# A change to a kernel

A Trainium2 kernel in raw Bass for eight cores. Each change is traced through the code before it is run; then its result is given, and at the end why.

## The inputs

From the reference program:

~~~python
kernel_name = 'mk_sandwich_d1_jaxref_4096_957ae6'
~~~

The reference program's inputs, by name, type and shape, before any split over the cores:

~~~text
L0_attn_u: float32 [4, 4096, 4096]
L0_attn_Lambda_ri: float32 [64, 2]
L0_attn_p_ri: float32 [64, 2]
L0_attn_q_ri: float32 [64, 2]
L0_attn_Vc_ri: float32 [64, 64, 2]
L0_attn_Ct_ri: float32 [1, 64, 2]
L0_attn_Bp: float32 [64, 1]
L0_attn_D: float32 [1]
L0_attn_log_step: float32 [1]
L0_ffn_gate_qweight: int32 [512, 11008]
L0_ffn_gate_scales: float32 [32, 11008]
L0_ffn_gate_qzeros: int32 [32, 1376]
L0_ffn_gate_g_idx: int32 [4096]
L0_ffn_up_qweight: int32 [512, 11008]
L0_ffn_up_scales: float32 [32, 11008]
L0_ffn_up_qzeros: int32 [32, 1376]
L0_ffn_up_g_idx: int32 [4096]
L0_ffn_down_qweight: int32 [1376, 4096]
L0_ffn_down_scales: float32 [86, 4096]
L0_ffn_down_qzeros: int32 [86, 512]
L0_ffn_down_g_idx: int32 [11008]
~~~

## The kernel

This version passes the check below. Parts that the changes do not touch are left out, as marked.

~~~python
import numpy as np
import ml_dtypes
import concourse.bass as bass
import concourse.mybir as mybir
from concourse.bass_utils import run_bass_kernel_spmd
F32 = mybir.dt.float32
BF16 = mybir.dt.bfloat16
U16 = mybir.dt.uint16
AF = mybir.ActivationFunctionType
ALU = mybir.AluOpType
P = 128
D = 4096
TOK = 2048
NT = TOK // P
INTER = 11008
NCH = INTER // P
EPS = 1e-5
NPL = 4
NG = 8
NBANK = 5
GB = [5, 6, 3, 4]
UB = [0, 1, 2, 7]
XSB = 7
NGRP = 22
RING = 4
NMG = 8
NKB = 11
TGW = 16384
UNITS = [(mg, kb) for mg in range(NMG) for kb in range(NKB)]
REM = [(0, 0), (2, 0), (0, 1), (2, 1), (1, 0), (1, 1)]
def inter_order():
    out = []
    for c in range(NCH):
        p = np.arange(P)
        if c < 80:
            kb, r = divmod(c, 8)
            s, h = divmod(r, 2)
            out.append(1024 * kb + 8 * p + 4 * h + s)
        else:
            third, nib = REM[c - 80]
            out.append(10240 + 2 * (128 * third + p) + nib)
    return np.concatenate(out)
def build_program():
    nc = bass.Bass("TRN2", target_bir_lowering=False)
    def dram_in(name, shape, dt):
        return nc.dram_tensor(name, list(shape), dt, kind="ExternalInput")
    x_h = dram_in("x", [TOK, D], F32)
# ... lines 48 to 64 left out
    out_h = nc.dram_tensor("out", [TOK, D], F32, kind="ExternalOutput")
    x1_h = nc.dram_tensor("x1_scr", [TOK, D], F32, kind="Internal")
    kpad_h = nc.dram_tensor("kpad_scr", [4224], BF16, kind="Internal")
    zc_h = {m: nc.dram_tensor("zc_" + m, [NCH, D], U16, kind="Internal") for m in "gu"}
    zcd_h = nc.dram_tensor("zc_d", [NCH, D], U16, kind="Internal")
    hs_h = nc.dram_tensor("h_scr", [4, P, NCH, 512], BF16, kind="Internal")
    wd_h = nc.dram_tensor("wd_scr", [NMG, P, NCH, 512], BF16, kind="Internal")
    base = (nc.sbuf_base + 31) // 32 * 32
    top = nc.sbuf_top
    def sba(name, shape, dt, at):
        nbytes = int(np.prod(shape[1:])) * mybir.dt.size(dt)
        assert at % 32 == 0 and base + at + nbytes <= top, (name, at, nbytes)
        return nc.alloc_sbuf_tensor_at(name, list(shape), dt, offset=base + at)
    def run(start, end):
        cur = [start]
        def place(name, shape, dt):
            at = (cur[0] + 31) // 32 * 32
            cur[0] = at + int(np.prod(shape[1:])) * mybir.dt.size(dt)
            assert cur[0] <= end, (name, cur[0], end)
            return sba(name, shape, dt, at)
        return place
    XT = 3936
    R0 = XT + 131072
    keep = run(0, XT)
    ident = keep("ident", [P, P], BF16)
# ... lines 90 to 99 left out
    xt = sba("xt", [P, 65536], BF16, XT)
    xps = xt[:].ap[0][0]
    def xt_ap(col, dims):
        return bass.AP(xt[:].tensor, xt[:].offset + col, [[xps, P]] + dims)
    def ubf(c):
        return xt[:, 3 * TGW + c * 512 + 256:3 * TGW + c * 512 + 384]
    def uT(c):
        return xt[:, 3 * TGW + c * 512 + 384:3 * TGW + c * 512 + 512]
    pa = run(XT, XT + 32768)
    tan = pa("tan_s", [P, 2048], F32)
    dd = pa("dd", [P, 2048], F32)
# ... lines 111 to 143 left out
    toep = sba("toep", [P, D], BF16, R0)
    xb = [sba(f"xb{i}", [P, D], F32, R0 + 8192 + 16384 * i) for i in range(3)]
# ... lines 146 to 171 left out
    pbank = [nc.psum_tensor(f"pb{i}", [P, 512], F32).__enter__() for i in range(8)]
    def pbf(i):
        return pbank[i][:].bitcast(BF16)
    def colap(t, off, dims, rows=P):
        a = t[:]
        return bass.AP(a.tensor, a.offset + off, [[a.ap[0][0], rows]] + dims)
    def twice(t, n):
        return colap(t, 0, [[0, 2], [1, n]])
    sems = {}
    for nm in ["d_par", "d_tn0", "d_tn1", "d_tn2", "d_tn3", "d_tab", "d_id", "d_z", "d_zst", "d_kp", "d_t0", "d_t1", "d_t2", "d_t3",
               "d_x00", "d_x01", "d_x10", "d_x11", "d_x20", "d_x21",
               "d_x1s0", "d_x1s1",
               "d_g0", "d_g1", "d_u0", "d_u1", "d_wl", "d_h85", "d_wst", "d_hst",
               "d_hl0", "d_hl1", "d_hl2", "d_hl3",
               "d_r0", "d_r1", "d_r2", "d_r3", "d_xw0", "d_xw1", "d_xe0", "d_xe1",
               "p_a", "p_u", "p_conv", "p_xs", "p_g", "p_up", "p_d",
               "v_seq", "v_a", "v_dd", "v_vec", "v_rec", "v_z", "v_s1", "v_y", "v_s2", "v_x1", "v_s3",
               "v_wg", "v_wu", "v_wd", "v_h", "v_s4", "v_f",
               "a_seq", "a_a", "a_s1", "a_un", "a_uT", "a_r2", "a_nbx", "a_x1n", "a_xt",
               "a_silu", "a_ev", "a_f"]:
        sems[nm] = nc.alloc_semaphore(name=nm)
    for q in range(NGRP):
        sems[f"d_h{q}"] = nc.alloc_semaphore(name=f"d_h{q}")
    for tt in range(4):
        for q in range(4):
            sems[f"d_o{tt}_{q}"] = nc.alloc_semaphore(name=f"d_o{tt}_{q}")
    S = type("S", (), sems)
    d_x = [[S.d_x00, S.d_x01], [S.d_x10, S.d_x11], [S.d_x20, S.d_x21]]
    d_tn = [S.d_tn0, S.d_tn1, S.d_tn2, S.d_tn3]
    d_t = [S.d_t0, S.d_t1, S.d_t2, S.d_t3]
    d_x1s = [S.d_x1s0, S.d_x1s1]
    d_w = {"g": [S.d_g0, S.d_g1], "u": [S.d_u0, S.d_u1]}
    d_hl = [S.d_hl0, S.d_hl1, S.d_hl2, S.d_hl3]
    d_r = [S.d_r0, S.d_r1, S.d_r2, S.d_r3]
# ... lines 206 to 212 left out
    def W(eng, tag, sem, val):
        if val <= 0 or seen.get((tag, sem.name), 0) >= val:
            return
        seen[(tag, sem.name)] = val
        eng.wait_ge(sem, val)
    def n_g(t, g):
        return NG * t + NG - g
    def tg_outer(m, i):
        return (m == "g" and i == 0) or (m == "u" and i == NCH - 1)
    def n_plane(m, i, s):
        if s == NPL - 1:
            return 7 * i + 7
        return 7 * i + (4 + s if tg_outer(m, i) else 1 + s)
    def n_bank(m, i, tg):
        if tg_outer(m, i) and tg < 3:
            return 7 * i + tg + 1
        return 7 * i + 4 + tg
    def n_wgrp(M, q):
        return 25 * M + (25 if q == NGRP - 1 else q + 1)
    def n_obank(M, tt):
        return 25 * M + 22 + tt
    def extra(i):
        return 1 <= i <= 6
    def units_by(i):
        return min(len(UNITS), i + 1 + min(i, 6))
    blk = nc.Block().__enter__()
    @blk.sync
    def _(sy):
        sy.dma_start(out=ssm[:], in_=sp_h.ap()).then_inc(S.d_par, 16)
        sy.dma_start(out=vct[:], in_=vct_h.ap()).then_inc(S.d_par, 16)
        sy.dma_start(out=bp[:], in_=bp_h.ap()).then_inc(S.d_par, 16)
        for p in range(4):
            sy.dma_start(out=tan[0:64, 512 * p:512 * p + 512],
                         in_=bass.AP(tan_h, 512 * p, [[0, 64], [1, 512]])
                         ).then_inc(d_tn[p], 16)
        sy.dma_start(out=tab128[:], in_=tab128_h.ap()).then_inc(S.d_tab, 16)
        sy.dma_start(out=tab32[:], in_=tab32_h.ap()).then_inc(S.d_tab, 16)
        sy.dma_start(out=ident[:], in_=idb_h.ap()).then_inc(S.d_id, 16)
        sy.dma_start(out=bass.AP(kpad_h, 0, [[P, 1], [1, P]]),
                     in_=zero_h.ap()).then_inc(S.d_kp, 16)
        def load_x(t):
            for h in range(2):
                sy.dma_start(out=xb[t % 3][:, 2048 * h:2048 * h + 2048],
                             in_=bass.AP(x_h, t * P * D + 2048 * h, [[D, P], [1, 2048]])
                             ).then_inc(d_x[t % 3][h], 16)
        load_x(0)
        for m in "gu":
            sy.dma_start(out=zs[m][:], in_=zq_h[m].ap()).then_inc(S.d_z, 16)
        sy.dma_start(out=zsd[:], in_=zqd_h.ap()).then_inc(S.d_z, 16)
        load_x(1)
        sy.wait_ge(S.v_a, 5)
        sy.dma_start(out=bass.AP(kpad_h, P, [[P, 32], [1, P]]),
                     in_=ktb[:]).then_inc(S.d_kp, 16)
        sy.wait_ge(S.d_kp, 32)
        for k in range(4):
            sy.dma_start(out=toep[:, 1024 * k:1024 * k + 1024],
                         in_=bass.AP(kpad_h, 1 + 1024 * k, [[1, P], [1, 1024]])
                         ).then_inc(d_t[k], 16)
        load_x(2)
        def store_x1(t, h):
            sy.wait_ge(S.v_x1, 4 * t + 2 * h + 2)
            sy.dma_start(out=bass.AP(x1_h, t * P * D + 2048 * h, [[D, P], [1, 2048]]),
                         in_=xb[t % 3][:, 2048 * h:2048 * h + 2048]
                         ).then_inc(d_x1s[h], 16)
        def load_w(m, i):
            W(sy, "sy", v_w[m], NPL * (i - 1))
            ds = d_w[m][i % 2]
            sy.dma_start(out=qw[m][i % 2][:],
                         in_=bass.AP(qw_h[m], i * P * 1024, [[1024, P], [1, 1024]])
                         ).then_inc(ds, 16)
            sy.dma_start(out=sc[m][i % 2][:],
                         in_=bass.AP(sc_h[m], i * D, [[512, 8], [0, 16], [1, 512]])
                         ).then_inc(ds, 16)
            sy.dma_start(out=zz[m][i % 2][:],
                         in_=bass.AP(zc_h[m], i * D, [[512, 8], [0, 16], [1, 512]])
                         ).then_inc(ds, 16)
        sy.wait_ge(S.v_z, 3)
        for m in "gu":
            sy.dma_start(out=bass.AP(zc_h[m], 0, [[32, P], [D, NCH], [1, 32]]),
                         in_=zu[m][:]).then_inc(S.d_zst, 16)
        sy.dma_start(out=bass.AP(zcd_h, 0, [[2752, P], [1, 2752]]),
                     in_=zud[:]).then_inc(S.d_zst, 16)
        for m_ in range(NT):
            store_x1(m_, 0)
            store_x1(m_, 1)
            if m_ + 3 < NT:
                for h in range(2):
                    sy.wait_ge(d_x1s[h], 16 * (m_ + 1))
                sy.wait_ge(S.a_x1n, 4 * m_ + 4)
                load_x(m_ + 3)
            if m_ == NT - 3:
                sy.wait_ge(S.d_zst, 48)
                for h in range(2):
                    sy.wait_ge(d_x1s[h], 16 * (m_ + 1))
                sy.wait_ge(S.a_x1n, 4 * m_ + 4)
                load_w("g", 0)
            if m_ == NT - 2:
                for h in range(2):
                    sy.wait_ge(d_x1s[h], 16 * (m_ + 1))
                sy.wait_ge(S.a_x1n, 4 * m_ + 4)
                load_w("u", 0)
        for h in range(2):
            sy.wait_ge(d_x1s[h], 16 * NT)
        sy.wait_ge(S.a_x1n, 4 * NT)
        def load_unit(u):
            mg, kb = UNITS[u]
            sy.dma_start(out=qd[:], in_=bass.AP(qd_h, (mg * NKB + kb) * P * 1024,
                                                [[1024, P], [1, 1024]])
                         ).then_inc(S.d_wl, 16)
            if kb < 10:
                at = 8 * kb * D + 512 * mg
                sy.dma_start(out=sd[:, 0:512],
                             in_=bass.AP(sd_h, at, [[D, 8], [0, 16], [1, 512]])
                             ).then_inc(S.d_wl, 16)
                sy.dma_start(out=zd[:, 0:512],
                             in_=bass.AP(zcd_h, at, [[D, 8], [0, 16], [1, 512]])
                             ).then_inc(S.d_wl, 16)
                return
            for k, third in enumerate((0, 2, 1)):
                at = (80 + 2 * third) * D + 512 * mg
                sy.dma_start(out=sd[:, 512 * k:512 * k + 512],
                             in_=bass.AP(sd_h, at, [[D, 2], [0, 64], [1, 512]])
                             ).then_inc(S.d_wl, 16)
                sy.dma_start(out=zd[:, 512 * k:512 * k + 512],
                             in_=bass.AP(zcd_h, at, [[D, 2], [0, 64], [1, 512]])
                             ).then_inc(S.d_wl, 16)
        def store_unit(u):
            mg, kb = UNITS[u]
            n = 8 if kb < 10 else 6
            sy.wait_ge(S.v_wd, NPL * (u + 1))
            sy.dma_start(out=bass.AP(wd_h, mg * P * NCH * 512 + 8 * kb * 512,
                                     [[NCH * 512, P], [1, 512 * n]]),
                         in_=wdo[:, 0:512 * n]).then_inc(S.d_wst, 16)
        def store_h(i):
            sy.wait_ge(S.v_h, 4 * i + 4)
            sy.dma_start(out=bass.AP(hs_h, 512 * i, [[NCH * 512, P], [P * NCH * 512, 4], [1, 512]]),
                         in_=hT[:].rearrange("p (a b) -> p a b", a=4)).then_inc(S.d_hst, 16)
        def load_ring(n):
            M, q = divmod(n, NGRP)
            if n >= RING:
                W(sy, "sy", S.p_d, n_wgrp((n - RING) // NGRP, (n - RING) % NGRP))
            wide = min(4, NCH - 4 * q) * 512
            sy.dma_start(out=ring[n % RING][:, 0:wide],
                         in_=bass.AP(wd_h, (M % NMG) * P * NCH * 512 + q * 2048,
                                     [[NCH * 512, P], [1, wide]])
                         ).then_inc(d_r[n % RING], 16)
        def load_h(b, q):
            wide = min(4, NCH - 4 * q) * 512
            sy.dma_start(out=hb[:, q * 2048:q * 2048 + wide],
                         in_=bass.AP(hs_h, b * P * NCH * 512 + q * 2048,
                                     [[NCH * 512, P], [1, wide]])
                         ).then_inc(d_h[q], 16)
# ... lines 365 to 386 left out
        sy.dma_start(out=hb[:, 512 * (NCH - 2):512 * (NCH - 1)],
                     in_=bass.AP(hs_h, 512 * (NCH - 2), [[NCH * 512, P], [1, 512]])
                     ).then_inc(d_h[NGRP - 1], 16)
        for tg in range(4):
# ... lines 391 to 407 left out
                    nh += 1
    @blk.gpsimd
    def _(g):
        for h in range(2):
            g.wait_ge(d_x1s[h], 16 * NT)
        g.wait_ge(S.p_up, 7 * NCH)
        g.wait_ge(S.v_h, 4 * NCH)
        g.wait_ge(S.d_wst, 16 * len(UNITS))
        def load_xrow(j, q):
            g.dma_start(out=xrow[j % 2][:, 1024 * q:1024 * q + 1024],
                        in_=bass.AP(x1_h, j * P * D + 1024 * q, [[D, P], [1, 1024]])
                        ).then_inc(d_xw[j % 2], 16)
        def store_out(j, q):
            g.wait_ge(S.v_f, 2 * j + q // 2 + 1)
            g.dma_start(out=bass.AP(out_h, j * P * D + 1024 * q, [[D, P], [1, 1024]]),
                        in_=orow[j % 4][:, 1024 * q:1024 * q + 1024]
                        ).then_inc(d_o[j % 4][q], 16)
        for tt in range(2):
            for q in range(4):
                g.wait_ge(S.p_d, n_wgrp(1, 8 * tt + 2 * q + 1))
                load_xrow(tt, q)
        for b in range(3):
            for tt in range(2):
                g.wait_ge(S.v_f, 2 * (4 * b + tt) + 2)
                for q in range(4):
                    g.wait_ge(S.p_d, n_wgrp(NMG * (b + 1), 8 * tt + 2 * q + 1))
                    load_xrow(4 * b + tt + 2, q)
                    if q == 3:
                        store_out(4 * b + tt, 0)
            for q in range(4):
                for tt in range(2 if q == 0 else 0, 4):
                    if q > 0:
                        g.wait_ge(S.p_d, n_wgrp(NMG * (b + 1) + q, 3 + 4 * tt))
                    store_out(4 * b + tt, q)
            for tt in range(2):
                for q in range(4):
                    g.wait_ge(S.p_d, n_wgrp(NMG * (b + 1) + 4, 8 * tt + 2 * q + 1))
                    load_xrow(4 * b + 4 + tt, q)
        for k in range(2):
            for q in range(4):
                g.wait_ge(S.p_d, n_wgrp(4 * NMG - 1, 3 + 4 * k + q))
                g.dma_start(out=xlast[k][:, 1024 * q:1024 * q + 1024],
                            in_=bass.AP(x1_h, (14 + k) * P * D + 1024 * q, [[D, P], [1, 1024]])
                            ).then_inc(d_xe[k], 16)
        for tt in range(4):
            for q in range(4):
                store_out(12 + tt, q)
        for tt in range(4):
            for q in range(4):
                g.wait_ge(d_o[tt][q], 64)
    @blk.scalar
    def _(sc_):
        seq = 0
        for p in range(4):
            sc_.dma_start(out=tan[64:128, 512 * p:512 * p + 512],
                          in_=bass.AP(tan_h, 2048 + 512 * p, [[0, 64], [1, 512]])
                          ).then_inc(d_tn[p], 16)
        sc_.wait_ge(S.d_par, 48)
        sc_.activation(out=step[:], in_=ssm[:, 10:11], func=AF.Exp).then_inc(S.a_a, 1)
        for p in range(4):
            sc_.wait_ge(S.v_dd, p + 1)
            sc_.activation(out=den[:, 512 * p:512 * p + 512], in_=dd[:, 512 * p:512 * p + 512],
                           func=AF.Square).then_inc(S.a_a, 1)
        def norm_u(t):
            nonlocal seq
            sc_.wait_ge(S.v_s1, t + 1)
            sc_.activation(out=r1[:, t:t + 1], in_=mv1[:, 2 * t + 1:2 * t + 2], func=AF.Ln,
                           bias=eps_t[:, 0:1]).then_inc(S.a_seq, 1)
            seq += 1
            sc_.wait_ge(S.a_seq, seq)
            sc_.activation(out=r1[:, t:t + 1], in_=r1[:, t:t + 1], func=AF.Exp,
                           scale=-0.5).then_inc(S.a_seq, 1)
            seq += 1
            sc_.wait_ge(S.a_seq, seq)
            sc_.mul(b1[:, t:t + 1], nm1[:, t:t + 1], r1[:, t:t + 1]).then_inc(S.a_seq, 1)
            seq += 1
            sc_.mul(s1[:, t:t + 1], ssm[:, 11:12], r1[:, t:t + 1]).then_inc(S.a_s1, 1)
            sc_.wait_ge(S.a_seq, seq)
            W(sc_, "a", S.p_u, NG * t)
            for h in (1, 0):
                sc_.activation(out=xt_ap(3 * TGW + 383 + 8192 * h, [[512, 16], [-1, 128]]),
                               in_=xb[t % 3][:, 2048 * h:2048 * h + 2048].rearrange(
                                   "p (a b) -> p a b", a=16),
                               func=AF.Identity, scale=r1[:, t:t + 1],
                               bias=b1[:, t:t + 1]).then_inc(S.a_un, 1)
        def copy_u(t, g):
            W(sc_, "a", S.p_u, n_g(t, g))
            if t > 0:
                W(sc_, "a", S.p_conv, n_g(t - 1, g))
            sc_.activation(out=xt_ap(3 * TGW + 4 * g * 512 + 384, [[512, 4], [1, 128]]),
                           in_=pbf(5 + g % 2)[:, 0:512].rearrange("p (a b) -> p a b", a=4),
                           func=AF.Identity).then_inc(S.a_uT, 1)
        def copy_x(t, s):
            sc_.wait_ge(S.p_xs, 4 * t + s + 1)
            W(sc_, "a", S.d_zst, 48)
            if t == NT - 2:
                W(sc_, "a", S.p_u, NG * NT)
            if t == NT - 1:
                W(sc_, "a", S.p_conv, NG * NT)
            sc_.activation(out=xt_ap((t // 4) * TGW + s * 512 + (t % 4) * 128,
                                     [[2048, 8], [1, 128]]),
                           in_=pbf(XSB).rearrange("p (a b) -> p a b", a=8),
                           func=AF.Identity).then_inc(S.a_xt, 1)
        def scale_y(t):
            nonlocal seq
            sc_.wait_ge(S.v_s2, t + 1)
            sc_.activation(out=r2[:, t:t + 1], in_=mv2[:, 2 * t + 1:2 * t + 2], func=AF.Ln,
                           bias=eps_t[:, 0:1]).then_inc(S.a_seq, 1)
            seq += 1
            sc_.wait_ge(S.a_seq, seq)
            sc_.activation(out=r2[:, t:t + 1], in_=r2[:, t:t + 1], func=AF.Exp,
                           scale=-0.5).then_inc(S.a_r2, 1)
            sc_.wait_ge(S.a_r2, t + 1)
            sc_.mul(nbx[:, t:t + 1], nm2[:, t:t + 1], r2[:, t:t + 1]).then_inc(S.a_nbx, 1)
        def norm_x1(t):
            nonlocal seq
            sc_.wait_ge(S.v_s3, t + 1)
            sc_.activation(out=r3[:, t:t + 1], in_=mv3[:, 2 * t + 1:2 * t + 2], func=AF.Ln,
                           bias=eps_t[:, 0:1]).then_inc(S.a_seq, 1)
            seq += 1
            sc_.wait_ge(S.a_seq, seq)
            sc_.activation(out=r3[:, t:t + 1], in_=r3[:, t:t + 1], func=AF.Exp,
                           scale=-0.5).then_inc(S.a_seq, 1)
            seq += 1
            sc_.wait_ge(S.a_seq, seq)
            sc_.mul(b3[:, t:t + 1], nm3[:, t:t + 1], r3[:, t:t + 1]).then_inc(S.a_seq, 1)
            seq += 1
            sc_.wait_ge(S.a_seq, seq)
        def part_x1(t, q):
            W(sc_, "a", S.p_xs, 4 * t + q - 1)
            sc_.activation(out=x1n[q % 2][:], in_=xb[t % 3][:, 1024 * q:1024 * q + 1024],
                           func=AF.Identity, scale=r3[:, t:t + 1],
                           bias=b3[:, t:t + 1]).then_inc(S.a_x1n, 1)
        norm_u(0)
        for g in range(NG - 1, -1, -1):
            copy_u(0, g)
        for t in range(NT + 1):
            if t >= 1:
                scale_y(t - 1)
            if t + 1 < NT:
                norm_u(t + 1)
            more = t + 1 < NT
            if more:
                copy_u(t + 1, 7)
                copy_u(t + 1, 6)
            if t >= 1:
                norm_x1(t - 1)
                part_x1(t - 1, 0)
                part_x1(t - 1, 1)
            if more:
                copy_u(t + 1, 5)
                copy_u(t + 1, 4)
            if t >= 1:
                copy_x(t - 1, 0)
                part_x1(t - 1, 2)
            if more:
                copy_u(t + 1, 3)
            if t >= 1:
                copy_x(t - 1, 1)
                part_x1(t - 1, 3)
            if more:
                copy_u(t + 1, 2)
            if t >= 1:
                copy_x(t - 1, 2)
            if more:
                copy_u(t + 1, 1)
            if t >= 1:
                copy_x(t - 1, 3)
            if more:
                copy_u(t + 1, 0)
        for i in range(NCH):
            for tg in range(4):
                sc_.wait_ge(S.p_g, n_bank("g", i, tg))
                W(sc_, "a", S.v_h, 4 * (i - 1) + tg + 1)
                sc_.activation(out=silu[tg][:], in_=pbank[GB[tg]][:],
                               func=AF.Silu).then_inc(S.a_silu, 1)
        for b in range(4):
            for mg in range(NMG):
                M = b * NMG + mg
                banks = GB if M % 2 == 0 else UB
                for tt in range(4):
                    sc_.wait_ge(S.p_d, n_obank(M, tt))
                    if M == 0:
                        W(sc_, "a", S.p_up, 7 * NCH)
# ... lines 592 to 595 left out
                    sc_.activation(out=orow[tt][:, 512 * mg:512 * mg + 512],
                                   in_=pbank[banks[tt]][:],
                                   func=AF.Identity).then_inc(S.a_ev, 1)
            for tt in range(4):
                j = 4 * b + tt
                sc_.wait_ge(S.v_s4, j + 1)
                sc_.activation(out=r4[:, j:j + 1], in_=mv4[:, 2 * j + 1:2 * j + 2], func=AF.Ln,
                               bias=eps_t[:, 0:1]).then_inc(S.a_seq, 1)
                seq += 1
                sc_.wait_ge(S.a_seq, seq)
                sc_.activation(out=r4[:, j:j + 1], in_=r4[:, j:j + 1], func=AF.Exp,
                               scale=-0.5).then_inc(S.a_seq, 1)
                seq += 1
                sc_.wait_ge(S.a_seq, seq)
                W(sc_, "a", S.a_nbx, j + 1)
                sc_.activation(out=c4[:, j:j + 1], in_=nm4[:, j:j + 1], func=AF.Identity,
                               scale=r4[:, j:j + 1], bias=nbx[:, j:j + 1]).then_inc(S.a_seq, 1)
                seq += 1
                sc_.wait_ge(S.a_seq, seq)
                for h in range(2):
                    half = orow[tt][:, 2048 * h:2048 * h + 2048]
# ... lines 617 to 619 left out
    def _(v):
        seq = 0
        def self_tick(inst):
            nonlocal seq
            inst.then_inc(S.v_seq, 1)
            seq += 1
        self_tick(v.memset(eps_t[:], EPS))
        self_tick(v.memset(vr2[:], 0.0))
        self_tick(v.memset(vd2[:], 0.0))
        v.wait_ge(S.a_a, 1)
        self_tick(v.tensor_scalar(out=sig[:], in0=step[:], scalar1=0.5, scalar2=None, op0=ALU.mult))
        self_tick(v.tensor_scalar(out=nsig[:], in0=step[:], scalar1=-0.5, scalar2=None, op0=ALU.mult))
# ... lines 632 to 649 left out
        def p22(i):
            return colap(pr4[i], 0, [[2, 2], [1, 2]])
# ... lines 652 to 670 left out
        def stats_x(t):
            for h in range(2):
                v.wait_ge(d_x[t % 3][h], 16 * (t // 3 + 1))
                for k in range(4 * h, 4 * h + 4):
                    self_tick(v.bn_stats(out=st1[t % 2][:, 6 * k:6 * k + 6],
                                         in_=xb[t % 3][:, 512 * k:512 * k + 512]))
            v.wait_ge(S.v_seq, seq)
            self_tick(v.bn_aggr(out=mv1[:, 2 * t:2 * t + 2], in_=st1[t % 2][:]))
            v.wait_ge(S.v_seq, seq)
            v.tensor_scalar(out=nm1[:, t:t + 1], in0=mv1[:, 2 * t:2 * t + 1], scalar1=-1.0,
                            scalar2=None, op0=ALU.mult).then_inc(S.v_s1, 1)
# ... lines 682 to 694 left out
        def kc(k):
            return colap(kk, k, [[8, 32]])
# ... lines 697 to 766 left out
        def stats_y(t):
            v.wait_ge(S.v_seq, seq)
            self_tick(v.bn_aggr(out=mv2[:, 2 * t:2 * t + 2], in_=st2[t % 2][:]))
            v.wait_ge(S.v_seq, seq)
            v.tensor_scalar(out=nm2[:, t:t + 1], in0=mv2[:, 2 * t:2 * t + 1], scalar1=-1.0,
                            scalar2=None, op0=ALU.mult).then_inc(S.v_s2, 1)
# ... lines 773 to 789 left out
        def take_y(t):
            v.wait_ge(S.a_s1, t + 1)
            for g in range(NG - 1, -1, -1):
                n = n_g(t, g)
                cut = yb[:, 512 * g:512 * g + 512]
                v.wait_ge(S.p_conv, n)
                v.scalar_tensor_tensor(out=cut, in0=xb[t % 3][:, 512 * g:512 * g + 512],
                                       scalar=s1[:, t:t + 1],
                                       in1=pbank[(n - 1) % NBANK][:],
                                       op0=ALU.mult, op1=ALU.add).then_inc(S.v_y, 1)
                v.wait_ge(S.v_y, n)
                self_tick(v.bn_stats(out=st2[t % 2][:, 6 * g:6 * g + 6], in_=cut))
        def pair(t, at=0):
            return t[:, at:at + 1024].rearrange("p (a b) -> p a b", a=2)
        def unpack(out, src, s):
            self_tick(v.tensor_scalar(out=out, in0=src, scalar1=4 * s, scalar2=15,
                                      op0=ALU.logical_shift_right, op1=ALU.bitwise_and))
# ... lines 807 to 865 left out
        def make_h(i):
            if i > 0:
                v.wait_ge(S.d_hst, 16 * i)
            for tg in range(4):
                v.wait_ge(S.a_silu, 4 * i + tg + 1)
                v.wait_ge(S.p_up, n_bank("u", i, tg))
                v.tensor_tensor(out=hT[:, 512 * tg:512 * tg + 512], in0=silu[tg][:],
                                in1=pbank[UB[tg]][:], op=ALU.mult).then_inc(S.v_h, 1)
# ... lines 874 to 897 left out
        for b in range(4):
            for mg in range(NMG):
                M = b * NMG + mg
# ... lines 901 to 926 left out
    def _(te):
        te.wait_ge(S.d_par, 48)
        te.matmul(pbank[1][:, 0:1], vct[:, 0:P], bp[:], start=True, stop=True)
        te.matmul(pbank[1][:, 1:2], vct[:, P:2 * P], bp[:], start=True,
                  stop=True).then_inc(S.p_a, 1)
        te.wait_ge(S.v_vec, 2)
        for p in range(4):
            te.wait_ge(S.v_rec, p + 1)
            for l0 in range(4 * p, 4 * p + 4):
                o = pbank[0][:, 16 * l0:16 * l0 + 16]
                te.matmul(o, rr[:, P * l0:P * l0 + P], vr2[:], start=True, stop=False)
                inst = te.matmul(o, dr[:, P * l0:P * l0 + P], vd2[:], start=False, stop=True)
        inst.then_inc(S.p_a, 1)
        te.wait_ge(S.d_tab, 32)
        te.wait_ge(S.v_a, 3)
        te.matmul(pbank[2][0:32, 0:256], aa[0][:], tab128[:, 32:288], start=True, stop=False)
        te.matmul(pbank[2][0:32, 0:256], aa[1][:], tab128[:, 288:544], start=False,
                  stop=True).then_inc(S.p_a, 1)
        te.wait_ge(S.v_a, 4)
        for k, gk in enumerate((0, 1, 2, 2)):
            inst = te.matmul(pbank[3][0:32, 0:P], tab32[:, 32 * gk:32 * gk + 32],
                             m12[:, P * k:P * k + P], start=(k == 0), stop=(k == 3))
        inst.then_inc(S.p_a, 1)
        te.wait_ge(S.d_id, 16)
        def turn_u(t, g):
            W(te, "p", S.a_un, 2 * t + (1 if g >= 4 else 2))
            W(te, "p", S.a_uT, n_g(t, g) - 2)
            for k in range(4):
                inst = te.transpose(pbf(5 + g % 2)[:, P * k:P * k + P], ubf(4 * g + k), ident[:])
            inst.then_inc(S.p_u, 1)
        def turn_x(t, s):
            W(te, "p", S.a_x1n, 4 * t + s + 1)
            W(te, "p", S.a_xt, 4 * t + s)
            for k in range(8):
                at = 4 * (k % 2) + k // 2
                inst = te.transpose(pbf(XSB)[:, P * k:P * k + P],
                                    x1n[s % 2][:, at:at + 1017:8], ident[:])
            inst.then_inc(S.p_xs, 1)
        def conv(t, g):
            n = n_g(t, g)
            bank = pbank[(n - 1) % NBANK]
            W(te, "p", S.v_y, n - NBANK)
            for c in range(4 * g - 1, -1, -1):
                W(te, "p", S.a_uT, n_g(t, c // 4))
                for k in range((4 * g - c + 3) // 8 + 1):
                    W(te, "p", d_t[k], 16)
                te.matmul(bank[:], uT(c), toep[:, P * (4 * g - c):P * (4 * g - c) + 512],
                          start=(c == 4 * g - 1), stop=False)
            for k in range(4):
                W(te, "p", S.a_uT, n_g(t, g))
                inst = te.matmul(bank[:, P * k:512], uT(4 * g + k), toep[:, 0:512 - P * k],
                                 start=(g == 0 and k == 0), stop=(k == 3))
            inst.then_inc(S.p_conv, 1)
        for g in range(NG - 1, -1, -1):
            turn_u(0, g)
        for t in range(NT):
            more = t + 1 < NT
            conv(t, 7)
            conv(t, 6)
            if more:
                turn_u(t + 1, 7)
            conv(t, 5)
            if more:
                turn_u(t + 1, 6)
            conv(t, 4)
            if more:
                turn_u(t + 1, 5)
            for g in (3, 2, 1, 0):
                conv(t, g)
                if more and g > 0:
                    turn_u(t + 1, g + 1)
                if t >= 1 and g > 0:
                    turn_x(t - 1, 3 - g)
            if more:
                turn_u(t + 1, 1)
            if t >= 1:
                turn_x(t - 1, 3)
            if more:
                turn_u(t + 1, 0)
        def mm(m, i, s, c, tg):
            bank = pbank[(GB if m == "g" else UB)[tg]]
            return te.matmul(bank[:], wt[m][:, P * c:P * c + P],
                             xt[:, TGW * tg + 512 * c:TGW * tg + 512 * c + 512],
                             start=(c == 0), stop=(c == 31))
        def product(m, i):
            free, gone = (S.a_silu, 4 * (i - 1)) if m == "g" else (S.v_h, 4 * (i - 1))
            for c in range(32):
                W(te, "p", v_w[m], NPL * i + c // 8 + 1)
                for tg in range(4):
                    if c == 0 and i > 0:
                        W(te, "p", free, gone + tg + 1)
                    inst = mm(m, i, c // 8, c, tg)
                    if c == 31 or (c % 8 == 7 and tg == 3):
                        inst.then_inc(p_c[m], 1)
        def product_by_bank(m, i, tg):
            if i > 0:
                W(te, "p", S.a_silu if m == "g" else S.v_h, 4 * (i - 1) + tg + 1)
            for c in range(32):
                W(te, "p", v_w[m], NPL * i + c // 8 + 1)
                inst = mm(m, i, c // 8, c, tg)
                if c == 31 or (c % 8 == 7 and tg == 3):
                    inst.then_inc(p_c[m], 1)
        te.wait_ge(S.v_y, NG * NT)
        for tg in range(3):
            te.wait_ge(S.a_xt, 16 * tg + 16)
            product_by_bank("g", 0, tg)
        for s in range(4):
            turn_x(NT - 1, s)
        te.wait_ge(S.a_xt, 64)
        product_by_bank("g", 0, 3)
        product("u", 0)
# ... lines 1038 to 1041 left out
        for tg in range(4):
            product_by_bank("u", NCH - 1, tg)
        n = 0
        for b in range(4):
            for mg in range(NMG):
                M = b * NMG + mg
# ... lines 1048 to 1101 left out
_NC_CACHE = {}
def layout_gate(qweight, scales, qzeros, order):
    q = np.ascontiguousarray(qweight[:, order]).view(np.uint16)
    q = q.reshape(4, P, NCH, P, 2).transpose(2, 1, 4, 0, 3)
    s = scales[:, order].reshape(4, 8, NCH, P).transpose(2, 1, 0, 3)
    main = np.ascontiguousarray(qzeros[:, 0:1280]).view(np.uint16)
    main = main.reshape(4, 8, 10, 4, 32, 2).transpose(1, 0, 3, 2, 5, 4).reshape(P, 20, 32)
    tail = np.ascontiguousarray(qzeros[:, 1280:1376]).view(np.uint8)
    tail = tail.reshape(4, 8, 3, 4, 32).transpose(1, 0, 3, 2, 4).reshape(P, 3, 32)
    tail = tail[:, [0, 2, 1], :].astype(np.uint16)
    z = np.concatenate([main, tail], axis=1)
    return (np.ascontiguousarray(q).reshape(NCH, P, 1024),
            np.ascontiguousarray(s).reshape(NCH, D), np.ascontiguousarray(z).reshape(P, 736))
def layout_down(qweight, qzeros):
    main = np.ascontiguousarray(qweight[0:1280]).view(np.uint16)
    main = main.reshape(10, P, NMG, 512, 2).transpose(2, 0, 1, 4, 3)
    tail = np.ascontiguousarray(qweight[1280:1376]).view(np.uint8).reshape(96, D, 4)
    tail = np.ascontiguousarray(tail.transpose(0, 2, 1)).reshape(3, P, NMG, 512)
    low = np.ascontiguousarray(np.stack([tail[0], tail[1]], axis=-1)).view(np.uint16)[..., 0]
    high = tail[2].astype(np.uint16)
    tail = np.stack([low, high], axis=2).transpose(1, 0, 2, 3)[:, None]
    q = np.concatenate([main, tail], axis=1)
    z = np.ascontiguousarray(qzeros).view(np.uint16)
    return np.ascontiguousarray(q).reshape(NMG, NKB, P, 1024), z.reshape(P, 688)
# ... lines 1126 to 1132 left out
    def arr(name, dt, shape):
        return np.ascontiguousarray(np.asarray(inputs[name]).reshape(shape), dt)
# ... lines 1135 to 1167 left out
~~~

## The check

Each version is built for the chip and then run in the instruction-level simulator with its race detector on. The run must end, and the outputs must be finite and agree with the reference within bounds. A version can fail by a data race, a semaphore race, a deadlock, NaN or inf, wrong values, a read of memory that it has not written, or a refusal by the build. The simulator fills memory that was never written with NaN and refuses most reads of bytes that still belong to an earlier tile. The race detector takes semaphore waits and drains, with what follows from them, as order. Queue order serves between TensorE's matmuls and transposes, except in the row-tile case below; on another engine it does not order a compute instruction's write after an earlier compute instruction's read, whatever the distance. It also counts as data races, when nothing orders them, two engines on one PSUM bank and 32-partition quadrant, reads included; two matmuls from different row tiles of one tiling mode into one bank and quadrant; and two Pool instructions in which different Q7 cores both read or both write the same 16 partitions, the cores being counted from each operand's start partition. A wait on an engine's compute instruction covers its earlier compute instructions. Most reads of SBUF or PSUM bytes last written under another tensor's name are refused, padding included.

## Change 1, to the kernel above

~~~diff
--- before.py
+++ after.py
@@ -17,10 +17,12 @@
 EPS = 1e-5
 NPL = 4
 NG = 8
-NBANK = 5
+NBANK = 7
 GB = [5, 6, 3, 4]
 UB = [0, 1, 2, 7]
 XSB = 7
+PIECE = [(24, 32), (16, 24), (8, 16), (4, 8), (0, 4)]
+PIECE_OF = [next(p for p, (lo, hi) in enumerate(PIECE) if lo <= c < hi) for c in range(32)]
 NGRP = 22
 RING = 4
 NMG = 8
@@ -101,10 +103,13 @@
     xps = xt[:].ap[0][0]
     def xt_ap(col, dims):
         return bass.AP(xt[:].tensor, xt[:].offset + col, [[xps, P]] + dims)
-    def ubf(c):
-        return xt[:, 3 * TGW + c * 512 + 256:3 * TGW + c * 512 + 384]
+    UB0, UT0 = 3 * TGW + 2 * D, 3 * TGW + 3 * D
     def uT(c):
-        return xt[:, 3 * TGW + c * 512 + 384:3 * TGW + c * 512 + 512]
+        return xt[:, UT0 + P * c:UT0 + P * c + P]
+    def x1T(tg, c):
+        if tg < 3:
+            return xt[:, TGW * tg + 512 * c:TGW * tg + 512 * c + 512]
+        return xt_ap(3 * TGW + P * c, [[D, 4], [1, P]])
     pa = run(XT, XT + 32768)
     tan = pa("tan_s", [P, 2048], F32)
     dd = pa("dd", [P, 2048], F32)
@@ -178,16 +183,17 @@
     def twice(t, n):
         return colap(t, 0, [[0, 2], [1, n]])
     sems = {}
-    for nm in ["d_par", "d_tn0", "d_tn1", "d_tn2", "d_tn3", "d_tab", "d_id", "d_z", "d_zst", "d_kp", "d_t0", "d_t1", "d_t2", "d_t3",
+    for nm in ["d_par", "d_tn0", "d_tn1", "d_tn2", "d_tn3", "d_tab", "d_z", "d_zst", "d_kp", "d_t0", "d_t1", "d_t2", "d_t3",
                "d_x00", "d_x01", "d_x10", "d_x11", "d_x20", "d_x21",
-               "d_x1s0", "d_x1s1",
+               "d_s00", "d_s01", "d_s10", "d_s11", "d_s20", "d_s21",
                "d_g0", "d_g1", "d_u0", "d_u1", "d_wl", "d_h85", "d_wst", "d_hst",
                "d_hl0", "d_hl1", "d_hl2", "d_hl3",
                "d_r0", "d_r1", "d_r2", "d_r3", "d_xw0", "d_xw1", "d_xe0", "d_xe1",
-               "p_a", "p_u", "p_conv", "p_xs", "p_g", "p_up", "p_d",
+               "d_ut0", "d_ut1", "d_ut2", "d_ut3", "d_ut4", "d_id",
+               "p_a", "p_conv", "p_xs", "p_g", "p_up", "p_d",
                "v_seq", "v_a", "v_dd", "v_vec", "v_rec", "v_z", "v_s1", "v_y", "v_s2", "v_x1", "v_s3",
                "v_wg", "v_wu", "v_wd", "v_h", "v_s4", "v_f",
-               "a_seq", "a_a", "a_s1", "a_un", "a_uT", "a_r2", "a_nbx", "a_x1n", "a_xt",
+               "a_seq", "a_a", "a_s1", "a_un", "a_r2", "a_nbx", "a_x1n", "a_xt",
                "a_silu", "a_ev", "a_f"]:
         sems[nm] = nc.alloc_semaphore(name=nm)
     for q in range(NGRP):
@@ -199,7 +205,8 @@
     d_x = [[S.d_x00, S.d_x01], [S.d_x10, S.d_x11], [S.d_x20, S.d_x21]]
     d_tn = [S.d_tn0, S.d_tn1, S.d_tn2, S.d_tn3]
     d_t = [S.d_t0, S.d_t1, S.d_t2, S.d_t3]
-    d_x1s = [S.d_x1s0, S.d_x1s1]
+    d_ut = [S.d_ut0, S.d_ut1, S.d_ut2, S.d_ut3, S.d_ut4]
+    d_x1s = [[S.d_s00, S.d_s01], [S.d_s10, S.d_s11], [S.d_s20, S.d_s21]]
     d_w = {"g": [S.d_g0, S.d_g1], "u": [S.d_u0, S.d_u1]}
     d_hl = [S.d_hl0, S.d_hl1, S.d_hl2, S.d_hl3]
     d_r = [S.d_r0, S.d_r1, S.d_r2, S.d_r3]
@@ -250,16 +257,18 @@
         sy.dma_start(out=ident[:], in_=idb_h.ap()).then_inc(S.d_id, 16)
         sy.dma_start(out=bass.AP(kpad_h, 0, [[P, 1], [1, P]]),
                      in_=zero_h.ap()).then_inc(S.d_kp, 16)
-        def load_x(t):
-            for h in range(2):
-                sy.dma_start(out=xb[t % 3][:, 2048 * h:2048 * h + 2048],
-                             in_=bass.AP(x_h, t * P * D + 2048 * h, [[D, P], [1, 2048]])
-                             ).then_inc(d_x[t % 3][h], 16)
-        load_x(0)
         for m in "gu":
             sy.dma_start(out=zs[m][:], in_=zq_h[m].ap()).then_inc(S.d_z, 16)
         sy.dma_start(out=zsd[:], in_=zqd_h.ap()).then_inc(S.d_z, 16)
-        load_x(1)
+        def turn_u(t, p):
+            lo, hi = PIECE[p]
+            W(sy, "sy", S.a_un, 2 * t + (1 if lo >= 16 else 2))
+            W(sy, "sy", S.p_conv, n_g(t - 1, lo // 4))
+            sy.dma_start(out=xt_ap(UT0 + P * lo, [[P, hi - lo], [1, P]]),
+                         in_=xt[:, UB0 + P * lo:UB0 + P * hi],
+                         transpose=True).then_inc(d_ut[p], 16)
+        for p in range(5):
+            turn_u(0, p)
         sy.wait_ge(S.v_a, 5)
         sy.dma_start(out=bass.AP(kpad_h, P, [[P, 32], [1, P]]),
                      in_=ktb[:]).then_inc(S.d_kp, 16)
@@ -268,12 +277,6 @@
             sy.dma_start(out=toep[:, 1024 * k:1024 * k + 1024],
                          in_=bass.AP(kpad_h, 1 + 1024 * k, [[1, P], [1, 1024]])
                          ).then_inc(d_t[k], 16)
-        load_x(2)
-        def store_x1(t, h):
-            sy.wait_ge(S.v_x1, 4 * t + 2 * h + 2)
-            sy.dma_start(out=bass.AP(x1_h, t * P * D + 2048 * h, [[D, P], [1, 2048]]),
-                         in_=xb[t % 3][:, 2048 * h:2048 * h + 2048]
-                         ).then_inc(d_x1s[h], 16)
         def load_w(m, i):
             W(sy, "sy", v_w[m], NPL * (i - 1))
             ds = d_w[m][i % 2]
@@ -292,27 +295,19 @@
                          in_=zu[m][:]).then_inc(S.d_zst, 16)
         sy.dma_start(out=bass.AP(zcd_h, 0, [[2752, P], [1, 2752]]),
                      in_=zud[:]).then_inc(S.d_zst, 16)
-        for m_ in range(NT):
-            store_x1(m_, 0)
-            store_x1(m_, 1)
-            if m_ + 3 < NT:
+        for t in range(NT):
+            if t == NT - 1:
                 for h in range(2):
-                    sy.wait_ge(d_x1s[h], 16 * (m_ + 1))
-                sy.wait_ge(S.a_x1n, 4 * m_ + 4)
-                load_x(m_ + 3)
-            if m_ == NT - 3:
-                sy.wait_ge(S.d_zst, 48)
-                for h in range(2):
-                    sy.wait_ge(d_x1s[h], 16 * (m_ + 1))
-                sy.wait_ge(S.a_x1n, 4 * m_ + 4)
+                    sy.wait_ge(d_x1s[1][h], 16 * 5)
                 load_w("g", 0)
-            if m_ == NT - 2:
-                for h in range(2):
-                    sy.wait_ge(d_x1s[h], 16 * (m_ + 1))
-                sy.wait_ge(S.a_x1n, 4 * m_ + 4)
-                load_w("u", 0)
+            if t + 1 < NT:
+                for p in range(5):
+                    turn_u(t + 1, p)
         for h in range(2):
-            sy.wait_ge(d_x1s[h], 16 * NT)
+            sy.wait_ge(d_x1s[2][h], 16 * 5)
+        load_w("u", 0)
+        for h in range(2):
+            sy.wait_ge(d_x1s[0][h], 16 * 6)
         sy.wait_ge(S.a_x1n, 4 * NT)
         def load_unit(u):
             mg, kb = UNITS[u]
@@ -408,8 +403,33 @@
                     nh += 1
     @blk.gpsimd
     def _(g):
+        def load_x(t):
+            for h in range(2):
+                g.dma_start(out=xb[t % 3][:, 2048 * h:2048 * h + 2048],
+                            in_=bass.AP(x_h, t * P * D + 2048 * h, [[D, P], [1, 2048]])
+                            ).then_inc(d_x[t % 3][h], 16)
+        def store_x1(t, h):
+            g.wait_ge(S.v_x1, 4 * t + 2 * h + 2)
+            g.dma_start(out=bass.AP(x1_h, t * P * D + 2048 * h, [[D, P], [1, 2048]]),
+                        in_=xb[t % 3][:, 2048 * h:2048 * h + 2048]
+                        ).then_inc(d_x1s[t % 3][h], 16)
+        g.wait_ge(d_tn[3], 32)
+        load_x(0)
+        load_x(1)
+        for t in range(NT):
+            if t == 0:
+                g.wait_ge(d_t[3], 16)
+                load_x(2)
+            store_x1(t, 0)
+            store_x1(t, 1)
+            if t + 3 < NT:
+                for h in range(2):
+                    g.wait_ge(d_x1s[t % 3][h], 16 * (t // 3 + 1))
+                g.wait_ge(S.a_x1n, 4 * t + 4)
+                load_x(t + 3)
         for h in range(2):
-            g.wait_ge(d_x1s[h], 16 * NT)
+            for k in range(3):
+                g.wait_ge(d_x1s[k][h], 16 * (6 if k == 0 else 5))
         g.wait_ge(S.p_up, 7 * NCH)
         g.wait_ge(S.v_h, 4 * NCH)
         g.wait_ge(S.d_wst, 16 * len(UNITS))
@@ -483,31 +503,14 @@
             seq += 1
             sc_.mul(s1[:, t:t + 1], ssm[:, 11:12], r1[:, t:t + 1]).then_inc(S.a_s1, 1)
             sc_.wait_ge(S.a_seq, seq)
-            W(sc_, "a", S.p_u, NG * t)
+            for p in range(5):
+                W(sc_, "a", d_ut[p], 16 * t)
             for h in (1, 0):
-                sc_.activation(out=xt_ap(3 * TGW + 383 + 8192 * h, [[512, 16], [-1, 128]]),
+                sc_.activation(out=xt_ap(UB0 + P - 1 + 2048 * h, [[P, 16], [-1, P]]),
                                in_=xb[t % 3][:, 2048 * h:2048 * h + 2048].rearrange(
                                    "p (a b) -> p a b", a=16),
                                func=AF.Identity, scale=r1[:, t:t + 1],
                                bias=b1[:, t:t + 1]).then_inc(S.a_un, 1)
-        def copy_u(t, g):
-            W(sc_, "a", S.p_u, n_g(t, g))
-            if t > 0:
-                W(sc_, "a", S.p_conv, n_g(t - 1, g))
-            sc_.activation(out=xt_ap(3 * TGW + 4 * g * 512 + 384, [[512, 4], [1, 128]]),
-                           in_=pbf(5 + g % 2)[:, 0:512].rearrange("p (a b) -> p a b", a=4),
-                           func=AF.Identity).then_inc(S.a_uT, 1)
-        def copy_x(t, s):
-            sc_.wait_ge(S.p_xs, 4 * t + s + 1)
-            W(sc_, "a", S.d_zst, 48)
-            if t == NT - 2:
-                W(sc_, "a", S.p_u, NG * NT)
-            if t == NT - 1:
-                W(sc_, "a", S.p_conv, NG * NT)
-            sc_.activation(out=xt_ap((t // 4) * TGW + s * 512 + (t % 4) * 128,
-                                     [[2048, 8], [1, 128]]),
-                           in_=pbf(XSB).rearrange("p (a b) -> p a b", a=8),
-                           func=AF.Identity).then_inc(S.a_xt, 1)
         def scale_y(t):
             nonlocal seq
             sc_.wait_ge(S.v_s2, t + 1)
@@ -533,48 +536,41 @@
             sc_.mul(b3[:, t:t + 1], nm3[:, t:t + 1], r3[:, t:t + 1]).then_inc(S.a_seq, 1)
             seq += 1
             sc_.wait_ge(S.a_seq, seq)
+        def copy_x(t, s):
+            sc_.wait_ge(S.p_xs, 4 * t + s + 1)
+            W(sc_, "a", S.d_zst, 48)
+            if t == NT - 2:
+                for p in range(5):
+                    W(sc_, "a", d_ut[p], 16 * NT)
+            if t == NT - 1:
+                W(sc_, "a", S.p_conv, NG * NT)
+            if t < 12:
+                to = xt_ap((t // 4) * TGW + s * 512 + (t % 4) * P, [[2048, 8], [1, P]])
+            else:
+                to = xt_ap(3 * TGW + (t % 4) * D + s * P, [[512, 8], [1, P]])
+            sc_.activation(out=to, in_=pbf(XSB).rearrange("p (a b) -> p a b", a=8),
+                           func=AF.Identity).then_inc(S.a_xt, 1)
         def part_x1(t, q):
             W(sc_, "a", S.p_xs, 4 * t + q - 1)
             sc_.activation(out=x1n[q % 2][:], in_=xb[t % 3][:, 1024 * q:1024 * q + 1024],
                            func=AF.Identity, scale=r3[:, t:t + 1],
                            bias=b3[:, t:t + 1]).then_inc(S.a_x1n, 1)
         norm_u(0)
-        for g in range(NG - 1, -1, -1):
-            copy_u(0, g)
         for t in range(NT + 1):
             if t >= 1:
                 scale_y(t - 1)
             if t + 1 < NT:
                 norm_u(t + 1)
-            more = t + 1 < NT
-            if more:
-                copy_u(t + 1, 7)
-                copy_u(t + 1, 6)
             if t >= 1:
                 norm_x1(t - 1)
                 part_x1(t - 1, 0)
                 part_x1(t - 1, 1)
-            if more:
-                copy_u(t + 1, 5)
-                copy_u(t + 1, 4)
-            if t >= 1:
                 copy_x(t - 1, 0)
                 part_x1(t - 1, 2)
-            if more:
-                copy_u(t + 1, 3)
-            if t >= 1:
                 copy_x(t - 1, 1)
                 part_x1(t - 1, 3)
-            if more:
-                copy_u(t + 1, 2)
-            if t >= 1:
                 copy_x(t - 1, 2)
-            if more:
-                copy_u(t + 1, 1)
-            if t >= 1:
                 copy_x(t - 1, 3)
-            if more:
-                copy_u(t + 1, 0)
         for i in range(NCH):
             for tg in range(4):
                 sc_.wait_ge(S.p_g, n_bank("g", i, tg))
@@ -948,12 +944,6 @@
                              m12[:, P * k:P * k + P], start=(k == 0), stop=(k == 3))
         inst.then_inc(S.p_a, 1)
         te.wait_ge(S.d_id, 16)
-        def turn_u(t, g):
-            W(te, "p", S.a_un, 2 * t + (1 if g >= 4 else 2))
-            W(te, "p", S.a_uT, n_g(t, g) - 2)
-            for k in range(4):
-                inst = te.transpose(pbf(5 + g % 2)[:, P * k:P * k + P], ubf(4 * g + k), ident[:])
-            inst.then_inc(S.p_u, 1)
         def turn_x(t, s):
             W(te, "p", S.a_x1n, 4 * t + s + 1)
             W(te, "p", S.a_xt, 4 * t + s)
@@ -966,47 +956,32 @@
             n = n_g(t, g)
             bank = pbank[(n - 1) % NBANK]
             W(te, "p", S.v_y, n - NBANK)
-            for c in range(4 * g - 1, -1, -1):
-                W(te, "p", S.a_uT, n_g(t, c // 4))
+            full = [c for c in range(4 * g - 1, -1, -1) if c >= 4 or g == 1]
+            last = [c for c in range(3, -1, -1) if g > 1]
+            def whole(c, start=False, stop=False):
+                W(te, "p", d_ut[PIECE_OF[c]], 16 * (t + 1))
                 for k in range((4 * g - c + 3) // 8 + 1):
                     W(te, "p", d_t[k], 16)
-                te.matmul(bank[:], uT(c), toep[:, P * (4 * g - c):P * (4 * g - c) + 512],
-                          start=(c == 4 * g - 1), stop=False)
+                return te.matmul(bank[:], uT(c), toep[:, P * (4 * g - c):P * (4 * g - c) + 512],
+                                 start=start, stop=stop)
+            for c in full:
+                whole(c, start=(c == 4 * g - 1))
             for k in range(4):
-                W(te, "p", S.a_uT, n_g(t, g))
+                W(te, "p", d_ut[PIECE_OF[4 * g + k]], 16 * (t + 1))
                 inst = te.matmul(bank[:, P * k:512], uT(4 * g + k), toep[:, 0:512 - P * k],
-                                 start=(g == 0 and k == 0), stop=(k == 3))
+                                 start=(g == 0 and k == 0), stop=(k == 3 and not last))
+            for c in last:
+                inst = whole(c, stop=(c == 0))
             inst.then_inc(S.p_conv, 1)
-        for g in range(NG - 1, -1, -1):
-            turn_u(0, g)
         for t in range(NT):
-            more = t + 1 < NT
-            conv(t, 7)
-            conv(t, 6)
-            if more:
-                turn_u(t + 1, 7)
-            conv(t, 5)
-            if more:
-                turn_u(t + 1, 6)
-            conv(t, 4)
-            if more:
-                turn_u(t + 1, 5)
-            for g in (3, 2, 1, 0):
+            for g in range(NG - 1, -1, -1):
                 conv(t, g)
-                if more and g > 0:
-                    turn_u(t + 1, g + 1)
-                if t >= 1 and g > 0:
+                if t >= 1 and g < 4:
                     turn_x(t - 1, 3 - g)
-            if more:
-                turn_u(t + 1, 1)
-            if t >= 1:
-                turn_x(t - 1, 3)
-            if more:
-                turn_u(t + 1, 0)
         def mm(m, i, s, c, tg):
             bank = pbank[(GB if m == "g" else UB)[tg]]
             return te.matmul(bank[:], wt[m][:, P * c:P * c + P],
-                             xt[:, TGW * tg + 512 * c:TGW * tg + 512 * c + 512],
+                             x1T(tg, c),
                              start=(c == 0), stop=(c == 31))
         def product(m, i):
             free, gone = (S.a_silu, 4 * (i - 1)) if m == "g" else (S.v_h, 4 * (i - 1))
~~~

### Trace

1. The diff in order.
   - `NBANK` goes 5 to 7; `PIECE` and `PIECE_OF` are added.
   - Flipped u (`UB0`) and transposed u (`UT0`) become contiguous areas in the last quarter of `xt`; `x1T` gives that quarter a new layout.
   - Semaphores: `p_u`, `a_uT` and two `d_x1s` go; five `d_ut` and six `d_x1s[t % 3][h]` come.
   - Sync: x loads and x1 stores leave, DMA transposes `turn_u` come, and the waits around `load_w("g", 0)` and `load_w("u", 0)` change.
   - Pool: takes `load_x` and `store_x1`.
   - ACT: `copy_u` goes, `norm_u` waits on `d_ut`, and `copy_x` gets a new address for t >= 12.
   - PE: `turn_u` goes, `conv` is reordered, and `mm` reads `x1T`.

2. Layout. The last quarter has 16384 columns: tile 12 at 0, 13 at 4096, 14 at 8192 (`UB0`), 15 at 12288 (`UT0`). `copy_x` writes column `(t % 4) * D + s * P + 512 * k`, which is chunk c = s + 4k at P*c. `x1T(3, c)` reads `3 * TGW + P * c` with `[[D, 4], [1, P]]`. These agree.
   Does tile 14 overwrite flipped u still needed? It waits for all five `d_ut` at 256, the last transposes. Tile 15 waits `p_conv` 128, the last convolution. Both close.

3. Flip. `xt_ap(UB0 + P - 1 + 2048 * h, [[P, 16], [-1, P]])` ends at column UB0 + 4095 for h = 1, block 15. h = 1 goes first, so `a_un` 2t+1 means blocks 16 to 31. `turn_u` waits 2t+1 for lo = 24 and 16, and 2t+2 below. This matches.

4. Could `turn_u(t, p)` overwrite uT while `conv(t-1)` reads it? `conv(t-1, g)` reads c up to 4g+3, so the last reader of a piece is g = lo // 4. For t = 1: lo 24 waits n_g(0, 6) = 2, lo 16 waits 4, lo 8 waits 6, lo 4 waits 7, lo 0 waits 8. For t = 15 the last wait is n_g(14, 0) = 120. For t = 0 every value is at most 0 and is skipped. Closed.
   The reverse side: `norm_u(t)` waits all `d_ut` at 16t before it rewrites the flipped area, so each `d_ut` has one DMA in flight.

5. Are the transposes legal? They are 2-byte data, SBUF to SBUF, issued from SP, with 128 partitions. `XT` = 3936 and every column offset in bytes are multiples of 32. All come from one stream, so the Trainium skill's warning about two transposing streams does not apply. Whether the builder takes the `[128, blocks, 128]` output form is not settled by the printed lines.

6. `conv`. For g = 7, `full` is c = 27 down to 4, starting at c = 27; then come the four diagonal matmuls, then c = 3 to 0 with stop at c = 0. For g = 1, `full` is 3 to 0 and `last` is empty, so stop is at k = 3. For g = 0 start is at k = 0 over all 512 columns. The largest Toeplitz slice ends at 28 * 128 + 512 = 4096. One `p_conv` is raised per call. Piece waits use 16(t+1). Sound.

7. Banks. Conv uses banks 0 to 6 and `XSB` is 7. With `v_y` at n - 7, conv number 8 returns to bank 0 after `take_y` number 1, which reads `(n - 1) % NBANK`. Gate matmuls into 5, 6, 3, 4 start after `v_y` 128. Bank 7 is used by u only after `a_xt` 64. Setup banks 0 to 3 precede `v_a` 5, hence the Toeplitz load, hence the first conv. Closed.

8. Deadlock at the start? Pool waits `d_tn[3]` 32, and both halves are issued without a wait on Pool. `load_x(0)` feeds `stats_x(0)`, then `norm_u(0)`, then `turn_u(0)`, then Sync goes on to `v_a` 5. `load_x(2)` waits `d_t[3]`, which follows. The printed lines show no cycle, though Vector's call order is left out.
   Middle trip t = 5: ACT's `norm_u(6)` waits `d_ut` 96, which needs `p_conv` 40. PE reaches that with `turn_x(3, s)` served by ACT's trip 4. No cycle.

9. Pool's `load_x(t + 3)` waits its own x1 stores and `a_x1n` 4t + 4, so the ACT reads of that `xb` slot are covered. Store semaphore counts: slot 0 has tiles 0, 3, ..., 15, which is 6; slots 1 and 2 have 5 each. The constants 6 and 5 agree.

10. Sync's weight loads. The old code placed `load_w("g", 0)` behind the stores of tile 13 and `sy.wait_ge(S.a_x1n, 4 * m_ + 4)` = 56, and `load_w("u", 0)` behind the stores of tile 14 and `a_x1n` = 60. The new code keeps only `d_x1s[1][h]` 80 and `d_x1s[2][h]` 80. The buffer addresses `qw`, `sc`, `zz` are left out. The retained store waits single out slot 1 for g and slot 2 for u, the `xb` slots of tiles 13 and 14, so the load buffers evidently lie over them.

11. Is the ACT read of tile 13 still covered for g? Sync passed `p_conv` 120, that is conv(14, 0). PE ran `turn_x(13, 2)` before it, which waited `a_x1n` 55. So `part_x1(13, 0..2)` are covered, while `part_x1(13, 3)`, reading columns 3072 to 4095 of `xb[1]`, is not. Whether the g buffers touch that quarter cannot be read off.

12. Is tile 14 covered for u? `part_x1(14, q)` reads `xb[2][:, 1024 * q:1024 * q + 1024]`, all four quarters. ACT runs it in trip 15, after `norm_x1(14)` and its `v_s3` 15. Sync's last waits are `a_un` 32 (`norm_u(15)`, in ACT's trip 14), `p_conv` 120 (before PE's `turn_x(14, 0)`), and `d_x1s[2]` 80.
   Could the store carry the order? `store_x1(14, h)` waits only `v_x1` 58 and 60, and the store reads the same bytes ACT reads. Those marks come from writing x1, which must precede the statistics behind `v_s3`, and so precede `part_x1(14)`. They cannot report ACT's later reads. Pool's last `a_x1n` wait is at t = 12, value 52.
   `sy.wait_ge(S.a_x1n, 4 * NT)` stands after `load_w("u", 0)`, too late. So the u load writes `xb[2]` bytes with nothing ordering it after ACT's reads, wherever in the slot the buffers lie.

13. Forecast. Transposes, layout, banks and conv order hold. The removed `a_x1n` 60 wait leaves the `load_w("u", 0)` DMA writes against the ACT reads in `part_x1(14, q)`, unordered on every schedule; the g load may add another against `part_x1(13, 3)`. The detector should report a data race. What remains uncertain is the left-out addresses of the weight buffers and the builder's view of the transpose operand.

Verdict before the run: it fails with a data race (chance of passing: 12 in 100).

### Result

The version failed with a data race.

~~~text
RaceCondition: Single-core race (core 0)
WRITE(zz_g0_141) without proper synchronization with prior op READ(xb1_122) which is Activation instruction #299, but this WRITE is only synchronized with Activation instructions through #298. The current op is SDMA packets on HWDGE queue of SP (qSPDynamicHW) engines 0,1,2,3,4,5,6,7 (#104 on engine 0).
Prior Instruction I-4334 : ACT Activation out=[dt.bfloat16@x1n1_126_set:[[1024, 128], [1, 1024]]] in=[dt.float32@xb1_122_set+3072:[[4096, 128], [1, 1024]], dt.float32@b3_61_set+13:[[16, 128], [1, 1]], dt.float32@r3_56_set+13:[[16, 128], [1, 1]], 0] func=ActivationFunctionType.Identity  update:S[a_x1n]++1
Current Instruction I-382 :  SP DMACopy out=[dt.uint16@zz_g0_141_set:[[512, 128], [1, 1], [1, 512]]] in=[dt.uint16@zc_g_set:[[512, 8], [0, 16], [1, 512]]] queue=qSPDynamicHW mode=Copy oob_is_err=True cce_op=AluOpType.bypass single_packet=False ant_dge_precooked=False  update:S[d_g0]+=16
~~~

## Trying a fix

Step 11 found this fault: I-4334 is `part_x1(13, 3)`, reading `xb1` from column 3072, and I-382 is the `zz_g0` write in `load_w("g", 0)`. Sync must regain `a_x1n` 56 there. Step 12's twin, `load_w("u", 0)`, must regain 60.

~~~diff
--- before.py
+++ after.py
@@ -300,4 +300,5 @@
                 for h in range(2):
                     sy.wait_ge(d_x1s[1][h], 16 * 5)
+                sy.wait_ge(S.a_x1n, 4 * (NT - 2))
                 load_w("g", 0)
             if t + 1 < NT:
@@ -306,4 +307,5 @@
         for h in range(2):
             sy.wait_ge(d_x1s[2][h], 16 * 5)
+        sy.wait_ge(S.a_x1n, 4 * (NT - 1))
         load_w("u", 0)
         for h in range(2):
~~~

Counts 56 and 60 are reached by `part_x1(13, 3)` and `part_x1(14, 3)`, so both loads follow every ACT read of their slots. Both waits stand after the last `turn_u(15, p)` is issued, and ACT, PE and Pool need nothing later from Sync to reach them, so no cycle is visible. `d_zst` 48 still reaches Sync through `copy_x`, PE and `p_conv`. A second race at left-out buffer addresses remains the main risk. Chance of passing: 86 in 100.

The patched version passed the check.

The run confirms the two added waits together; the patched version was not run on a chip. The wait for 56 cures the reported race. The wait for 60 was not tested alone, and its need rests on left-out buffer addresses, although the try's cause says that it "must regain 60". The patch keeps the whole change and gives up only the overlap of each load with ACT's last reads.

## Why change 1 failed

The deciding rule comes from the check's text: semaphore waits, with what follows from them, give order. The old code protected the g load with `sy.wait_ge(S.a_x1n, 4 * m_ + 4)` at `m_ == NT - 3`, and the u load with the same line at `m_ == NT - 2`. On a chip engines meet only through semaphores, as the Trainium skill's architecture page says, so the load could overwrite x1 before it is normalised.

The trace in hindsight. The forecast of a data race was right. Step 11 decided it: it left exactly the reported read uncovered. Its doubt whether the g buffers touch that quarter is settled by the message, and step 10's guess about overlapping buffers, made from left-out addresses, is confirmed for `zz_g0`; the message does not place the other g buffers. The u race of step 12, which the trace ranked first, is likely but was not reported; the patched version waits for 60 there. Step 5's doubt about the transpose form is settled for the build and the simulator, since the patched version keeps it. Step 8 rested partly on Vector's left-out call order, and the patched version ran to its end.

To carry over. When loads move to another queue and their waits are rewritten, list every reader and writer of the bytes that a later load reuses, and check that a wait, directly or through what follows from it, covers each one's last access; a store's completion does not by itself cover another engine's read of the same buffer.
